# First version of the wide-and-deep recommendation kernel in raw Bass: embedding gather, split-float32r matmul layers and a streamed weight ring over four batch units

A Trainium2 kernel in raw Bass, reviewed for correctness before it was run.

## The reference

~~~python
import numpy as np
import jax
import jax.numpy as jnp
def _softmax(x, axis=-1):
    return jax.nn.softmax(x, axis=axis)
def _gelu(x):
    return jax.nn.gelu(x, approximate=True)
def _silu(x):
    return jax.nn.silu(x)
def _sigmoid(x):
    return jax.nn.sigmoid(x)
def _layernorm(x, axis=-1, eps=1e-05):
    m = jnp.mean(x, axis=axis, keepdims=True)
    v = jnp.var(x, axis=axis, keepdims=True)
    return (x - m) / jnp.sqrt(v + eps)
def _scatter_add(tgt, idx, src, axis=0):
    return tgt.at[idx].add(src)
def _segment_sum(src, seg, n):
    return jax.ops.segment_sum(src, seg, n)
kernel_name = 'mk_rec_standalone_d1_rec_r8_7264b7'
def setup_inputs(seed: int=0):
    np.random.seed(seed)
    _w = jnp.asarray
    def _rec_inputs():
        import jax
        import jax.numpy as jnp
        _rk = jax.random.key(seed)
        r_numerical_features = 8.7408e-05 + 1.0001 * jax.random.normal(jax.random.fold_in(_rk, 1), (2048, 13), jnp.float32)
        r_cat_features = jnp.stack([jax.random.randint(jax.random.fold_in(jax.random.fold_in(_rk, 2), 0), (2048,), 4, 99994, jnp.int32), jax.random.randint(jax.random.fold_in(jax.random.fold_in(_rk, 2), 1), (2048,), 0, 99999, jnp.int32), jax.random.randint(jax.random.fold_in(jax.random.fold_in(_rk, 2), 2), (2048,), 1, 99998, jnp.int32), jax.random.randint(jax.random.fold_in(jax.random.fold_in(_rk, 2), 3), (2048,), 2, 99995, jnp.int32), jax.random.randint(jax.random.fold_in(jax.random.fold_in(_rk, 2), 4), (2048,), 0, 99999, jnp.int32), jax.random.randint(jax.random.fold_in(jax.random.fold_in(_rk, 2), 5), (2048,), 4, 12500, jnp.int32), jax.random.randint(jax.random.fold_in(jax.random.fold_in(_rk, 2), 6), (2048,), 0, 99999, jnp.int32), jax.random.randint(jax.random.fold_in(jax.random.fold_in(_rk, 2), 7), (2048,), 0, 99993, jnp.int32), jax.random.randint(jax.random.fold_in(jax.random.fold_in(_rk, 2), 8), (2048,), 2, 99998, jnp.int32), jax.random.randint(jax.random.fold_in(jax.random.fold_in(_rk, 2), 9), (2048,), 2, 12500, jnp.int32), jax.random.randint(jax.random.fold_in(jax.random.fold_in(_rk, 2), 10), (2048,), 2, 12500, jnp.int32), jax.random.randint(jax.random.fold_in(jax.random.fold_in(_rk, 2), 11), (2048,), 2, 99998, jnp.int32), jax.random.randint(jax.random.fold_in(jax.random.fold_in(_rk, 2), 12), (2048,), 1, 99995, jnp.int32), jax.random.randint(jax.random.fold_in(jax.random.fold_in(_rk, 2), 13), (2048,), 5, 12500, jnp.int32), jax.random.randint(jax.random.fold_in(jax.random.fold_in(_rk, 2), 14), (2048,), 8, 12500, jnp.int32), jax.random.randint(jax.random.fold_in(jax.random.fold_in(_rk, 2), 15), (2048,), 0, 99999, jnp.int32), jax.random.randint(jax.random.fold_in(jax.random.fold_in(_rk, 2), 16), (2048,), 9, 99999, jnp.int32), jax.random.randint(jax.random.fold_in(jax.random.fold_in(_rk, 2), 17), (2048,), 2, 99998, jnp.int32), jax.random.randint(jax.random.fold_in(jax.random.fold_in(_rk, 2), 18), (2048,), 3, 12500, jnp.int32), jax.random.randint(jax.random.fold_in(jax.random.fold_in(_rk, 2), 19), (2048,), 6, 99997, jnp.int32), jax.random.randint(jax.random.fold_in(jax.random.fold_in(_rk, 2), 20), (2048,), 5, 12500, jnp.int32), jax.random.randint(jax.random.fold_in(jax.random.fold_in(_rk, 2), 21), (2048,), 0, 99999, jnp.int32), jax.random.randint(jax.random.fold_in(jax.random.fold_in(_rk, 2), 22), (2048,), 1, 12500, jnp.int32), jax.random.randint(jax.random.fold_in(jax.random.fold_in(_rk, 2), 23), (2048,), 4, 99999, jnp.int32), jax.random.randint(jax.random.fold_in(jax.random.fold_in(_rk, 2), 24), (2048,), 0, 99997, jnp.int32), jax.random.randint(jax.random.fold_in(jax.random.fold_in(_rk, 2), 25), (2048,), 3, 12500, jnp.int32)], axis=0)
        return (r_numerical_features, r_cat_features)
    r_numerical_features, r_cat_features = _rec_inputs()
    def _L0_rec_setup():
        import jax, jax.numpy as jnp
        import numpy as np
        NUM_TABLES = 26
        VOCAB = 12500
        EMB_DIM = 64
        BATCH = 4096
        NUM_NUMERICAL = 13
        DEEP_UNITS = [1024, 1024, 512, 256, 1]
        key = jax.random.key(seed)
        ks = jax.random.split(key, 16)
        inp = {}
        inp['numerical_features'] = jax.random.normal(ks[0], (BATCH, NUM_NUMERICAL), dtype=jnp.float32)
        inp['cat_features'] = jax.random.randint(ks[1], (NUM_TABLES, BATCH), 0, VOCAB, dtype=jnp.int32)
        inp['emb_tables'] = jax.random.normal(ks[2], (NUM_TABLES, VOCAB, EMB_DIM), dtype=jnp.float32) * 0.05
        in_dim = NUM_NUMERICAL + NUM_TABLES * EMB_DIM
        inp['w_wide'] = jax.random.normal(ks[3], (in_dim, 1), dtype=jnp.float32) * (1.0 / np.sqrt(in_dim))
        inp['b_wide'] = jnp.zeros((1,), dtype=jnp.float32)
        dims = [in_dim] + DEEP_UNITS
        for i in range(len(DEEP_UNITS)):
            inp[f'w{i}'] = jax.random.normal(ks[4 + i], (dims[i], dims[i + 1]), dtype=jnp.float32) * (1.0 / np.sqrt(dims[i]))
            inp[f'b{i}'] = jnp.zeros((dims[i + 1],), dtype=jnp.float32)
        return inp
    _L0_rec_all = _L0_rec_setup()
    _L0_rec_in = {k: v for k, v in _L0_rec_all.items() if k in ('emb_tables', 'w_wide', 'b_wide', 'w0', 'b0', 'w1', 'b1', 'w2', 'b2', 'w3', 'b3', 'w4', 'b4')}
    del _L0_rec_all
    return {'r_numerical_features': r_numerical_features, 'r_cat_features': r_cat_features, 'L0_rec_emb_tables': _L0_rec_in['emb_tables'], 'L0_rec_w_wide': _L0_rec_in['w_wide'], 'L0_rec_b_wide': _L0_rec_in['b_wide'], 'L0_rec_w0': _L0_rec_in['w0'], 'L0_rec_b0': _L0_rec_in['b0'], 'L0_rec_w1': _L0_rec_in['w1'], 'L0_rec_b1': _L0_rec_in['b1'], 'L0_rec_w2': _L0_rec_in['w2'], 'L0_rec_b2': _L0_rec_in['b2'], 'L0_rec_w3': _L0_rec_in['w3'], 'L0_rec_b3': _L0_rec_in['b3'], 'L0_rec_w4': _L0_rec_in['w4'], 'L0_rec_b4': _L0_rec_in['b4']}
def reference(r_numerical_features, r_cat_features, L0_rec_emb_tables, L0_rec_w_wide, L0_rec_b_wide, L0_rec_w0, L0_rec_b0, L0_rec_w1, L0_rec_b1, L0_rec_w2, L0_rec_b2, L0_rec_w3, L0_rec_b3, L0_rec_w4, L0_rec_b4):
    import jax
    import jax.numpy as jnp
    def _L0_rec_ref(numerical_features, cat_features, emb_tables, w_wide, b_wide, w0, b0, w1, b1, w2, b2, w3, b3, w4, b4):
        import jax, jax.numpy as jnp
        import numpy as np
        NUM_TABLES = 26
        VOCAB = 12500
        EMB_DIM = 64
        BATCH = 4096
        NUM_NUMERICAL = 13
        DEEP_UNITS = [1024, 1024, 512, 256, 1]
        table_ids = jnp.arange(NUM_TABLES)[:, None]
        emb = emb_tables[table_ids, cat_features]
        emb_flat = jnp.transpose(emb, (1, 0, 2)).reshape(emb.shape[1], NUM_TABLES * EMB_DIM)
        x = jnp.concatenate([numerical_features, emb_flat], axis=1)
        linear_out = jax.nn.relu(x @ w_wide + b_wide)
        h = x
        for w, b in ((w0, b0), (w1, b1), (w2, b2), (w3, b3)):
            h = jax.nn.relu(h @ w + b)
        dnn_out = h @ w4 + b4
        return jax.nn.sigmoid(dnn_out + linear_out)
    y = _L0_rec_ref(r_numerical_features, r_cat_features, L0_rec_emb_tables, L0_rec_w_wide, L0_rec_b_wide, L0_rec_w0, L0_rec_b0, L0_rec_w1, L0_rec_b1, L0_rec_w2, L0_rec_b2, L0_rec_w3, L0_rec_b3, L0_rec_w4, L0_rec_b4)
    return y
_drawn_inputs = setup_inputs
def setup_inputs(seed=0):
    import zlib
    import numpy as np
    out = dict(_drawn_inputs(seed))
    spreads = {'L0_rec_b0': (0.0, 0.8),
     'L0_rec_b1': (0.0, 0.571),
     'L0_rec_b2': (0.0, 0.321),
     'L0_rec_b3': (0.0, 2.0)}
    factors = {'L0_rec_emb_tables': 4.665,
     'L0_rec_w0': 5.392,
     'L0_rec_w1': 5.933,
     'L0_rec_w3': 6.642,
     'L0_rec_w_wide': 4.164}
    for name, (base, spread) in spreads.items():
        noise = np.random.default_rng([zlib.crc32(name.encode()), seed]).standard_normal(out[name].shape)
        drawn = base * np.exp(spread * noise) if base else spread * noise
        out[name] = jnp.asarray(drawn.astype(out[name].dtype))
    for name, factor in factors.items():
        out[name] = (out[name] * factor).astype(out[name].dtype)
    return out
~~~

## The kernel

A first version; none has passed the check yet.

The kernel computes the whole wide-and-deep forward pass for 2048 samples in four units of 512, with activations kept transposed so that each hidden layer's output feeds the next hidden layer as the moving operand. Embedding rows are gathered by indirect DMA, turned in 32x32 blocks on VectorE, and split with the weights into high and low float32r parts, so three fast products stand in for one fp32 product. Weights stream through a four-slot ring, the wide branch accumulates on VectorE, and the next unit's input preparation overlaps the current unit's later layers. All ordering is by hand-counted semaphores.

~~~python
import concourse.bass as bass
import concourse.mybir as mybir
from contextlib import ExitStack
F32 = mybir.dt.float32
F32R = mybir.dt.float32r
I32 = mybir.dt.int32
ALU = mybir.AluOpType
ACT = mybir.ActivationFunctionType
P = 128
BATCH = 2048
TABLES, VOCAB, EMB = 26, 12500, 64
NUM = 13
UNITS = [512, 512, 512, 512]
UNIT = max(UNITS)
BLK = 32
G = P // BLK
QF = TABLES // G
Q = QF + 1
KT0 = TABLES * EMB // P
D0, D1, D2, D3 = 1024, 1024, 512, 256
M0, M1, M2, M3 = D0 // P, D1 // P, D2 // P, D3 // P
WS = 4
XS = 2
HS = 4
ST1, ST2 = KT0, KT0 + M0
STREAM = ST2 + M1 // 2
SPLIT = M0 + M1 + M2
TILES = SPLIT + M3
ADDS = KT0 + 1
SUBS = BATCH // P
C0, C6 = BATCH // BLK, BATCH // (2 * BLK)
NB = M0 + M1 + M2 + M3
COL_W4, COL_WW, COL_WN, COL_BW, COL_B4 = NB, NB + M3, NB + M3 + KT0, NB + M3 + KT0 + 1, NB + M3 + KT0 + 2
COL_AT = COL_B4 + 1
COLS = COL_AT + 2
def uses(s):
    return len(range(s, STREAM, WS))
def build(nc, num_t, cat, emb, w0e, w0n, w1, w2, w3, params, out):
    ctx = ExitStack()
    with ctx:
        def sb(name, shape, dt=F32):
            return ctx.enter_context(nc.sbuf_tensor(name, shape, dt))
        def sem(name):
            return ctx.enter_context(nc.semaphore(name))
        par = sb("par", [P, COLS])
        ones = sb("ones", [P, 1])
        cat_in = sb("cat_in", [P, QF * C0 + C6], I32)
        idx = sb("idx", [P, QF * C0 + C6], I32)
        idx_now = sb("idx_now", [P, QF * UNIT // BLK + UNIT // (2 * BLK)], I32)
        rows = [sb(f"rows{q}", [P, UNIT // BLK if q < QF else UNIT // (2 * BLK), EMB]) for q in range(Q)]
        turned = sb("turned", [P, 2, UNIT])
        cat_f, wrap = turned[:, 0, 0:QF * C0 + C6], turned[:, 1, 0:QF * C0 + C6]
        last_x = sb("last_x", [P, UNIT])
        x_h = sb("x_h", [P, XS, 2, UNIT], F32R)
        x_l = sb("x_l", [P, XS, 2, UNIT], F32R)
        num_in = sb("num_in", [NUM, UNIT])
        num_x = sb("num_x", [P, UNIT], F32R)
        num_w = sb("num_w", [P, D0], F32R)
        wide = sb("wide", [P, UNIT])
        wide_all = sb("wide_all", [P, UNIT])
        w_in = sb("w_in", [P, WS, D0])
        w_h = sb("w_h", [P, WS, D0], F32R)
        w_l = sb("w_l", [P, WS, D0], F32R)
        w3_h = sb("w3_h", [P, M2, D3], F32R)
        w3_l = sb("w3_l", [P, M2, D3], F32R)
        h_f = sb("h_f", [P, HS, UNIT])
        even_h = sb("even_h", [P, M0, UNIT], F32R)
        even_l = sb("even_l", [P, M0, UNIT], F32R)
        odd_h = sb("odd_h", [P, M1, UNIT], F32R)
        odd_l = sb("odd_l", [P, M1, UNIT], F32R)
        relu_w = sb("relu_w", [P, UNIT // P])
        logit = sb("logit", [P, UNIT // P])
        prob = sb("prob", [P, SUBS])
        bank = [ctx.enter_context(nc.psum_tensor(f"bank{m}", [P, 512], F32)) for m in range(8)]
        LAST = bank[6]
        params_here, cat_here = sem("params_here"), sem("cat_here")
        w3_here, wn_here = sem("w3_here"), sem("wn_here")
        num_here = sem("num_here")
        w_here = [sem(f"w_here{s}") for s in range(WS)]
        rows_here = [sem(f"rows_here{q}") for q in range(Q)]
        const_set, idx_step, idx_ready, idx_copied = sem("const_set"), sem("idx_step"), sem("idx_ready"), sem("idx_copied")
        fixed_hi, fixed_lo = sem("fixed_hi"), sem("fixed_lo")
        rows_free, rows_turned, last_placed = sem("rows_free"), sem("rows_turned"), sem("last_placed")
        x_hi, x_split = sem("x_hi"), sem("x_split")
        num_hi, num_split = sem("num_hi"), sem("num_split")
        wide_added, wide_copied = sem("wide_added"), sem("wide_copied")
        w_hi, w_split, w_used = sem("w_hi"), sem("w_split"), sem("w_used")
        summed, relu_done, h_hi, h_split = sem("summed"), sem("relu_done"), sem("h_hi"), sem("h_split")
        logits_done, wide_relu, logits_read, probs_done = sem("logits_done"), sem("wide_relu"), sem("logits_read"), sem("probs_done")
        stored = sem("stored")
        block = ctx.enter_context(nc.Block())
        def wait(eng, s, value):
            if not (isinstance(value, int) and value <= 0):
                eng.wait_ge(s, value)
        ends = {ST1 - 1: M0, ST2 - 1: M0 + M1, STREAM - 1: SPLIT}
        USED = STREAM - len(ends)
        def wait_used(eng, u, kt):
            if kt in ends:
                eng.wait_ge(summed, TILES * u + ends[kt])
            else:
                eng.wait_ge(w_used, USED * u + kt + 1 - sum(e < kt for e in ends))
        def raw(ap):
            return ap.bitcast(F32)
        wn_in = h_f[0:NUM, 0:2, :].rearrange("p s n -> p (s n)")
        w3_in = h_f[:, 2:4, :].rearrange("p s n -> p (s n)").rearrange("p (k n) -> p k n", k=M2)
        @block.sync
        def _(sp):
            sp.dma_start(cat_in[:], cat).then_inc(cat_here, 16)
            sp.dma_start(par[:], params).then_inc(params_here, 16)
            sp.dma_start(wn_in, w0n).then_inc(wn_here, 16)
            sp.dma_start(num_in[:], num_t[:, 0:UNIT]).then_inc(num_here, 16)
            sp.dma_start(w3_in, w3.rearrange("(k p) n -> p k n", p=P)).then_inc(w3_here, 16)
            def stream(u, more):
                for kt in range(STREAM):
                    if kt < WS:
                        wait(sp, w_split, STREAM * u)
                    else:
                        sp.wait_ge(w_split, STREAM * u + kt + 1 - WS)
                    to = w_in[:, kt % WS, :]
                    if kt < ST1:
                        src = w0e[kt]
                    elif kt < ST2:
                        src = w1[(kt - ST1) * P:(kt - ST1 + 1) * P, :]
                    else:
                        to = to.rearrange("p (k n) -> p k n", k=2)
                        src = w2.rearrange("(j k p) n -> j p k n", k=2, p=P)[kt - ST2]
                    sp.dma_start(to, src).then_inc(w_here[kt % WS], 16)
                    if more and kt == ST1:
                        sp.wait_ge(num_split, u + 1)
                        sp.dma_start(num_in[:], num_t[:, bass.ts(u + 1, UNIT)]).then_inc(num_here, 16)
            with sp.Fori(0, len(UNITS) - 1) as u:
                stream(u, True)
            stream(len(UNITS) - 1, False)
            sp.wait_ge(probs_done, len(UNITS))
            sp.dma_start(out, prob[:]).then_inc(stored, 16)
            sp.wait_ge(stored, 16)
        @block.gpsimd
        def _(pool):
            pool.memset(ones[:], 1.0).then_inc(const_set, 1)
            pool.memset(raw(num_w[:]), 0.0)
            pool.memset(raw(num_x[:]), 0.0).then_inc(const_set, 1)
            def gather(u, index, index_last):
                for q in range(Q):
                    if not isinstance(u, int):
                        pool.wait_ge(rows_turned, Q * u + q + 1 - Q)
                        pool.sem_inc(rows_free, 1)
                    for c in range(UNIT // BLK if q < QF else UNIT // (2 * BLK)):
                        at = index(q, c) if q < QF else index_last(c)
                        pool.indirect_dma_start(
                            rows[q][:, c, :], None, emb, bass.IndirectOffsetOnAxis(ap=at, axis=0)).then_inc(rows_here[q], 16)
            pool.wait_ge(idx_ready, 1)
            gather(0, lambda q, c: idx[:, q * C0 + c:q * C0 + c + 1],
                   lambda c: idx[:, QF * C0 + c:QF * C0 + c + 1])
            n, n6 = UNIT // BLK, UNIT // (2 * BLK)
            with pool.Fori(1, len(UNITS)) as u:
                for q in range(Q):
                    pool.wait_ge(rows_here[q], 16 * (n if q < QF else n6) * u)
                pool.tensor_copy(idx_now[:, 0:QF * n].rearrange("p (q c) -> p q c", q=QF),
                                 idx[:, 0:QF * C0].rearrange("p (q c) -> p q c", q=QF)[:, :, bass.ts(u, n)])
                pool.tensor_copy(idx_now[:, QF * n:QF * n + n6],
                                 idx[:, QF * C0:QF * C0 + C6][:, bass.ts(u, n6)]).then_inc(idx_copied, 1)
                pool.wait_ge(idx_copied, u)
                gather(u, lambda q, c: idx_now[:, q * n + c:q * n + c + 1],
                       lambda c: idx_now[:, QF * n + c:QF * n + c + 1])
        @block.scalar
        def _(act):
            def split_w(u, kt):
                s = kt % WS
                act.wait_ge(w_here[s], 16 * (uses(s) * u + kt // WS + 1))
                if kt >= WS:
                    wait_used(act, u, kt - WS)
                elif not (isinstance(u, int) and u == 0):
                    wait_used(act, u - 1, STREAM - 1 - (STREAM - 1 - kt) % WS)
                nc.scalar.copy(w_h[:, s, :], w_in[:, s, :]).then_inc(w_hi, 1)
            def split_x(u, q):
                act.wait_ge(rows_turned, Q * u + q + 1)
                if q == QF:
                    t6 = turned[:, 0, :].rearrange("p (b c i) -> p b c i", b=2, i=BLK)
                    x6 = last_x[:].rearrange("p (c h i) -> p c h i", h=2, i=BLK)
                    for h in range(2):
                        for b in range(2):
                            last = nc.scalar.copy(x6[64 * b:64 * b + 64, :, h, :], t6[64 * h:64 * h + 64, b, :, :])
                    last.then_inc(last_placed, 1)
                    act.wait_ge(last_placed, u + 1)
                if q >= XS:
                    wait_used(act, u, 2 * (q - XS) + 1)
                elif not (isinstance(u, int) and u == 0):
                    wait_used(act, u - 1, ST1 - 1)
                if q == QF:
                    nc.scalar.copy(x_h[:, q % XS, 0, :], last_x[:]).then_inc(x_hi, 1)
                else:
                    nc.scalar.copy(x_h[:, q % XS, :, :], turned[:]).then_inc(x_hi, 1)
            def split_num(u):
                act.wait_ge(num_here, 16 * (u + 1))
                nc.scalar.copy(num_x[0:NUM, :], num_in[:])
                nc.scalar.copy(num_x[64:64 + NUM, :], num_in[:]).then_inc(num_hi, 1)
            def evacuate(u, layer):
                t0 = (0, M0, M0 + M1, SPLIT)[layer]
                count = (M0, M1, M2, M3)[layer]
                dst = (even_h, odd_h, even_h, None)[layer]
                def relu(m):
                    t = t0 + m
                    act.wait_ge(summed, TILES * u + t + 1)
                    if layer == 3:
                        act.wait_ge(h_split, SPLIT * u + SPLIT)
                    elif t >= HS:
                        act.wait_ge(h_split, SPLIT * u + t + 1 - HS)
                    elif t < M3:
                        wait(act, logits_done, u)
                    nc.scalar.activation(h_f[:, m % HS, :], bank[m if layer < 3 else 4 + m][:], ACT.Relu,
                                         bias=par[:, t:t + 1]).then_inc(relu_done, 1)
                def hi(m):
                    act.wait_ge(relu_done, TILES * u + t0 + m + 1)
                    nc.scalar.copy(dst[:, m, :], h_f[:, m % HS, :]).then_inc(h_hi, 1)
                for m in range(count):
                    relu(m)
                    if m and layer < 3:
                        hi(m - 1)
                if layer < 3:
                    hi(count - 1)
            def start_unit(u):
                for q in range(XS):
                    split_x(u, q)
                split_num(u)
            def start_stream(u):
                for kt in range(WS):
                    split_w(u, kt)
            def unit(u, more):
                for q in range(XS, Q):
                    split_w(u, 2 * q)
                    split_w(u, 2 * q + 1)
                    split_x(u, q)
                for kt in (2 * Q, 2 * Q + 1):
                    split_w(u, kt)
                act.wait_ge(wide_added, ADDS * (u + 1))
                wait(act, logits_done, u)
                nc.scalar.copy(wide_all[:], wide[:]).then_inc(wide_copied, 1)
                evacuate(u, 0)
                for kt in range(2 * Q + 2, ST2 + 1):
                    split_w(u, kt)
                evacuate(u, 1)
                for kt in range(ST2 + 1, STREAM):
                    split_w(u, kt)
                if more:
                    start_unit(u + 1)
                evacuate(u, 2)
                if more:
                    start_stream(u + 1)
                evacuate(u, 3)
                act.wait_ge(logits_read, u + 1)
                nc.scalar.activation(prob[:, bass.ts(u, UNIT // P)], logit[:], ACT.Sigmoid,
                                     bias=par[:, COL_B4:COL_B4 + 1]).then_inc(probs_done, 1)
            act.wait_ge(w3_here, 16)
            nc.scalar.copy(w3_h[:], w3_in).then_inc(fixed_hi, 1)
            act.wait_ge(wn_here, 16)
            act.wait_ge(const_set, 2)
            nc.scalar.copy(num_w[0:NUM, :], wn_in)
            nc.scalar.copy(num_w[BLK:BLK + NUM, :], wn_in).then_inc(fixed_hi, 1)
            act.wait_ge(params_here, 16)
            start_stream(0)
            start_unit(0)
            with act.Fori(0, len(UNITS) - 1) as u:
                unit(u, True)
            unit(len(UNITS) - 1, False)
        @block.vector
        def _(dve):
            def row_numbers():
                dve.wait_ge(cat_here, 16)
                nc.vector.tensor_copy(cat_f, cat_in[:]).then_inc(idx_step, 1)
                dve.wait_ge(idx_step, 1)
                nc.vector.tensor_scalar(wrap, cat_f, 0.0, float(VOCAB), ALU.is_lt, ALU.mult).then_inc(idx_step, 1)
                dve.wait_ge(idx_step, 2)
                nc.vector.tensor_tensor(cat_f, cat_f, wrap, ALU.add).then_inc(idx_step, 1)
                dve.wait_ge(idx_step, 3)
                nc.vector.tensor_scalar(wrap, cat_f, float(VOCAB - 1), 0.0, ALU.min, ALU.max).then_inc(idx_step, 1)
                dve.wait_ge(idx_step, 4)
                dve.wait_ge(params_here, 16)
                for q in range(QF):
                    nc.vector.tensor_scalar(idx[:, q * C0:(q + 1) * C0], wrap[:, q * C0:(q + 1) * C0],
                                            par[:, COL_AT:COL_AT + 1], float(q * G * VOCAB), ALU.add, ALU.add)
                nc.vector.tensor_scalar(idx[:, QF * C0:], wrap[:, QF * C0:],
                                        par[:, COL_AT + 1:COL_AT + 2], None, ALU.add).then_inc(idx_ready, 1)
            def split_w(u, kt):
                s = kt % WS
                dve.wait_ge(w_hi, STREAM * u + kt + 1)
                nc.vector.tensor_tensor(w_l[:, s, :], w_in[:, s, :], raw(w_h[:, s, :]), ALU.subtract).then_inc(w_split, 1)
            def add_wide(u, n, x, kt):
                weight = par[:, COL_WW + kt:COL_WW + kt + 1]
                if n == 0:
                    wait(dve, wide_copied, u)
                    nc.vector.tensor_scalar(wide[:], x, weight, None, ALU.mult).then_inc(wide_added, 1)
                else:
                    dve.wait_ge(wide_added, ADDS * u + n)
                    nc.vector.scalar_tensor_tensor(wide[:], x, weight, wide[:], ALU.mult, ALU.add).then_inc(wide_added, 1)
            def split_x(u, q):
                n = UNIT // BLK if q < QF else UNIT // (2 * BLK)
                dve.wait_ge(rows_here[q], 16 * n * (u + 1))
                wait(dve, x_split, Q * u + q)
                if q < QF:
                    to = turned[:].rearrange("p b (c i) -> p c b i", i=BLK)
                else:
                    to = turned[:, 0, :].rearrange("p (b c i) -> p c b i", b=2, i=BLK)
                nc.vector.transpose(to, rows[q][:].rearrange("p c (b i) -> p c b i", i=BLK)).then_inc(rows_turned, 1)
                if q < QF:
                    dve.wait_ge(rows_turned, Q * u + q + 1)
                    for b in range(2):
                        add_wide(u, 2 * q + b + (q >= XS), turned[:, b, :], 2 * q + b)
                    dve.wait_ge(x_hi, Q * u + q + 1)
                    nc.vector.tensor_tensor(x_l[:, q % XS, :, :], turned[:], raw(x_h[:, q % XS, :, :]),
                                            ALU.subtract).then_inc(x_split, 1)
                else:
                    dve.wait_ge(last_placed, u + 1)
                    add_wide(u, ADDS - 1, last_x[:], KT0 - 1)
                    dve.wait_ge(x_hi, Q * u + q + 1)
                    nc.vector.tensor_tensor(x_l[:, q % XS, 0, :], last_x[:], raw(x_h[:, q % XS, 0, :]),
                                            ALU.subtract).then_inc(x_split, 1)
            def split_num(u):
                dve.wait_ge(num_hi, u + 1)
                dve.wait_ge(wide_added, ADDS * u + 2 * XS)
                nc.vector.scalar_tensor_tensor(wide[0:NUM, :], num_in[:], par[0:NUM, COL_WN:COL_WN + 1], wide[0:NUM, :],
                                               ALU.mult, ALU.add).then_inc(wide_added, 1)
                for g in (1, 3):
                    last = nc.vector.tensor_tensor(num_x[BLK * g:BLK * g + NUM, :], num_in[:], raw(num_x[0:NUM, :]), ALU.subtract)
                last.then_inc(num_split, 1)
            def evacuate(u, layer):
                t0 = (0, M0, M0 + M1)[layer]
                hi, lo = ((even_h, even_l), (odd_h, odd_l), (even_h, even_l))[layer]
                for m in range((M0, M1, M2)[layer]):
                    dve.wait_ge(h_hi, SPLIT * u + t0 + m + 1)
                    nc.vector.tensor_tensor(lo[:, m, :], h_f[:, m % HS, :], raw(hi[:, m, :]), ALU.subtract).then_inc(h_split, 1)
            def start_unit(u):
                for q in range(XS):
                    split_x(u, q)
                split_num(u)
            def start_stream(u):
                for kt in range(WS):
                    split_w(u, kt)
            def unit(u, more):
                for q in range(XS, Q):
                    split_w(u, 2 * q)
                    split_w(u, 2 * q + 1)
                    split_x(u, q)
                for kt in (2 * Q, 2 * Q + 1):
                    split_w(u, kt)
                evacuate(u, 0)
                for kt in range(2 * Q + 2, ST2 + 1):
                    split_w(u, kt)
                evacuate(u, 1)
                for kt in range(ST2 + 1, STREAM):
                    split_w(u, kt)
                if more:
                    start_unit(u + 1)
                evacuate(u, 2)
                if more:
                    start_stream(u + 1)
                dve.wait_ge(logits_done, u + 1)
                nc.vector.tensor_scalar(relu_w[:], LAST[:, 8:8 + UNIT // P], par[:, COL_BW:COL_BW + 1], 0.0,
                                        ALU.add, ALU.max).then_inc(wide_relu, 1)
                dve.wait_ge(wide_relu, u + 1)
                nc.vector.tensor_tensor(logit[:], LAST[:, 0:UNIT // P], relu_w[:], ALU.add).then_inc(logits_read, 1)
            row_numbers()
            dve.wait_ge(fixed_hi, 1)
            nc.vector.tensor_tensor(w3_l[:], w3_in, raw(w3_h[:]), ALU.subtract).then_inc(fixed_lo, 1)
            dve.wait_ge(fixed_hi, 2)
            for g in (2, 3):
                last = nc.vector.tensor_tensor(num_w[BLK * g:BLK * g + NUM, :], wn_in, raw(num_w[0:NUM, :]), ALU.subtract)
            last.then_inc(fixed_lo, 1)
            dve.wait_ge(params_here, 16)
            start_stream(0)
            start_unit(0)
            with dve.Fori(0, len(UNITS) - 1) as u:
                unit(u, True)
            unit(len(UNITS) - 1, False)
        @block.tensor
        def _(pe):
            def products(dst, wh, wl, m, xh, xl, start, stop):
                cols = slice(m * P, (m + 1) * P)
                nc.tensor.matmul(dst, wh[:, cols], xh, start=start, stop=False)
                nc.tensor.matmul(dst, wh[:, cols], xl, start=False, stop=False)
                return nc.tensor.matmul(dst, wl[:, cols], xh, start=False, stop=stop)
            def input_tile(u, kt, s, xs, b, stop=False):
                pe.wait_ge(w_split, STREAM * u + kt + 1)
                for m in range(M0):
                    last = products(bank[m][:], w_h[:, s, :], w_l[:, s, :], m, x_h[:, xs, b, :], x_l[:, xs, b, :], False, stop)
                    if stop:
                        last.then_inc(summed, 1)
                if not stop:
                    last.then_inc(w_used, 1)
            def unit(u):
                pe.wait_ge(num_split, u + 1)
                wait(pe, relu_done, TILES * u)
                for m in range(M0):
                    if m == 6:
                        wait(pe, logits_read, u)
                    nc.tensor.matmul(bank[m][:], num_w[:, m * P:(m + 1) * P], num_x[:], start=True, stop=False)
                with pe.Fori(0, QF // 2) as j:
                    for i in range(2):
                        pe.wait_ge(x_split, Q * u + 2 * j + i + 1)
                        for b in range(2):
                            input_tile(u, 4 * j + 2 * i + b, 2 * i + b, i, b)
                pe.wait_ge(x_split, Q * (u + 1))
                input_tile(u, KT0 - 1, (KT0 - 1) % WS, QF % XS, 0, stop=True)
                for k in range(M0):
                    s = (KT0 + k) % WS
                    pe.wait_ge(w_split, STREAM * u + KT0 + k + 1)
                    pe.wait_ge(h_split, SPLIT * u + k + 1)
                    for m in range(M1):
                        if k == 0:
                            pe.wait_ge(relu_done, TILES * u + m + 1)
                        last = products(bank[m][:], w_h[:, s, :], w_l[:, s, :], m, even_h[:, k, :], even_l[:, k, :],
                                        k == 0, k == M0 - 1)
                        if k == M0 - 1:
                            last.then_inc(summed, 1)
                    if k < M0 - 1:
                        last.then_inc(w_used, 1)
                for k in range(M1):
                    s, half = (ST2 + k // 2) % WS, slice(k % 2 * D2, (k % 2 + 1) * D2)
                    pe.wait_ge(w_split, STREAM * u + ST2 + k // 2 + 1)
                    pe.wait_ge(h_split, SPLIT * u + M0 + k + 1)
                    for m in range(M2):
                        if k == 0:
                            pe.wait_ge(relu_done, TILES * u + M0 + m + 1)
                        last = products(bank[m][:], w_h[:, s, half], w_l[:, s, half], m, odd_h[:, k, :], odd_l[:, k, :],
                                        k == 0, k == M1 - 1)
                        if k == M1 - 1:
                            last.then_inc(summed, 1)
                    if k % 2 and k < M1 - 1:
                        last.then_inc(w_used, 1)
                for k in range(M2):
                    pe.wait_ge(h_split, SPLIT * u + M0 + M1 + k + 1)
                    for m in range(M3):
                        if k == 0:
                            pe.wait_ge(relu_done, TILES * u + M0 + 4 + m + 1)
                        last = products(bank[4 + m][:], w3_h[:, k, :], w3_l[:, k, :], m, even_h[:, k, :], even_l[:, k, :],
                                        k == 0, k == M2 - 1)
                        if k == M2 - 1:
                            last.then_inc(summed, 1)
                pe.wait_ge(wide_copied, u + 1)
                for c in range(UNIT // P):
                    nc.tensor.matmul(LAST[:, 8 + c:9 + c], wide_all[:, c * P:(c + 1) * P], ones[:], start=True, stop=True)
                pe.wait_ge(relu_done, TILES * u + TILES)
                for c in range(UNIT // P):
                    for k in range(M3):
                        last = nc.tensor.matmul(LAST[:, c:c + 1], h_f[:, k, c * P:(c + 1) * P], par[:, COL_W4 + k:COL_W4 + k + 1],
                                                start=k == 0, stop=k == M3 - 1)
                last.then_inc(logits_done, 1)
            pe.wait_ge(fixed_lo, 2)
            pe.wait_ge(params_here, 16)
            pe.wait_ge(const_set, 2)
            with pe.Fori(0, len(UNITS)) as u:
                unit(u)
def kernel(r_numerical_features, r_cat_features, L0_rec_emb_tables, L0_rec_w_wide, L0_rec_b_wide, L0_rec_w0, L0_rec_b0,
           L0_rec_w1, L0_rec_b1, L0_rec_w2, L0_rec_b2, L0_rec_w3, L0_rec_b3, L0_rec_w4, L0_rec_b4):
    import numpy as np
    import concourse.bacc as bacc
    from concourse.bass_utils import run_bass_kernel_spmd
    def tiles(w):
        w = w[NUM:].reshape(TABLES, 2, BLK, -1)
        full = w[:QF * G].reshape(QF, G, 2, BLK, -1).transpose(0, 2, 1, 3, 4).reshape(2 * QF, P, -1)
        last = w[QF * G:].transpose(1, 0, 2, 3).reshape(1, P, -1)
        return np.concatenate([full, last])
    def columns(v):
        return np.asarray(v).reshape(-1, P).T
    w_wide, w0 = np.asarray(L0_rec_w_wide), np.asarray(L0_rec_w0)
    table = np.arange(P).reshape(P, 1) // BLK
    first_row = np.concatenate([table, QF * G + table % 2], axis=1) * VOCAB
    w_wide_num = np.concatenate([w_wide[:NUM], np.zeros((P - NUM, 1), w_wide.dtype)])
    params = np.concatenate([
        columns(L0_rec_b0), columns(L0_rec_b1), columns(L0_rec_b2), columns(L0_rec_b3), columns(L0_rec_w4),
        tiles(w_wide)[:, :, 0].T, w_wide_num,
        np.broadcast_to(np.asarray(L0_rec_b_wide), (P, 1)), np.broadcast_to(np.asarray(L0_rec_b4), (P, 1)),
        first_row.astype(np.float32)], axis=1)
    cat = np.asarray(r_cat_features)
    cat_full = cat[:QF * G].reshape(QF, G, C0, BLK).transpose(1, 3, 0, 2).reshape(P, QF * C0)
    cat_last = cat[QF * G:].reshape(2, C6, 2, BLK).transpose(2, 0, 3, 1).reshape(P, C6)
    arrays = {
        "num_t": np.asarray(r_numerical_features).T, "cat": np.concatenate([cat_full, cat_last], axis=1),
        "emb": np.asarray(L0_rec_emb_tables).reshape(TABLES * VOCAB, EMB),
        "w0e": tiles(w0), "w0n": w0[:NUM], "w1": np.asarray(L0_rec_w1), "w2": np.asarray(L0_rec_w2),
        "w3": np.asarray(L0_rec_w3), "params": params,
    }
    arrays = {n: np.ascontiguousarray(a) for n, a in arrays.items()}
    nc = bacc.Bacc("TRN2", target_bir_lowering=False, num_devices=1)
    aps = [nc.dram_tensor(n, a.shape, mybir.dt.from_np(a.dtype), kind="ExternalInput").ap() for n, a in arrays.items()]
    out = nc.dram_tensor("probs", (P, SUBS), F32, kind="ExternalOutput").ap()
    build(nc, *aps, out)
    r = run_bass_kernel_spmd(nc, [arrays], core_ids=[0])
    return r.results[0]["probs"].T.reshape(BATCH, 1)
~~~

## The check

The check is the build for the chip, then a run in the instruction-level simulator with its race detector on. The run must end, and the outputs must be finite and agree with the reference within bounds. The ways it can end:

A. it passes
B. a data race: two accesses to the same memory (SBUF, PSUM or DRAM) that nothing orders, a PSUM bank conflict among them
C. a semaphore race: a wait that different increments can meet, or an increment or clear that is not ordered with a wait and can change what the wait sees
D. deadlock or hang: instructions wait on each other for ever, whether the build finds the cycle, the simulator stops, or the run times out
E. NaN or inf turns up in an output or on the way
F. wrong values: finite, but they differ from the reference by more than the check allows
G. a read of memory that was never written or still holds another tile's data, or an access out of bounds
H. the build refuses the kernel: no space, an operand or instruction that the hardware rules do not allow, or a check of the builder such as low-precision accumulation
I. the chip stops the program with an error

## The review, before the run

**Space.** The SBUF tensors sum to 196,524 bytes per partition, about 192 KiB, under the roughly 208 KiB usable on trn2. The eight `bank` tensors fill PSUM exactly.

**Weight ring.** Slots restart each unit, with 25 tiles over 4 slots. `uses(s)` gives 7, 6, 6, 6, so `16 * (uses(s) * u + kt // WS + 1)` is exact.
- SP reloads a slot only after `w_split` of tile kt-4. VectorE reaches that after `w_hi`, so both readers are done.
- `w_used` rises 12 (layer 0) + 7 (layer 1) + 3 (layer 2) = 22 = `USED`. Tiles 12, 20 and 24 are covered by `summed` through `ends`.
- Across units, `STREAM - 1 - (STREAM - 1 - kt) % WS` gives 24, 21, 22, 23, the last users of slots 0 to 3.

**Input slots.** `x_h` for q ≥ 2 waits on tile 2(q-2)+1. For q < 2 in a later unit it waits for all eight layer-0 sums. `x_l` follows `x_hi`. PE's `s = 2*i+b` equals kt % 4 and `xs = i` equals q % 2.

**`turned`, `last_x`.** Each transpose waits for `x_split` of the previous q, which follows ScalarE's `x_hi`. The four placing copies are closed by `last_placed` on both engines.

**Wide sum.** The adds are n = 0..3, numeric as the fifth, then 5..12 and 13: 14 = `ADDS`. `wide_copied` guards reuse of `wide`; `logits_done` guards `wide_all`.

**`h_f`.** Every t0 is a multiple of 4, so m % 4 = t % 4 and `h_split` ≥ t-3 frees the slot. Layer 3 waits for all 20 splits. Slots 0 and 1 wait for `logits_done`. The startup use as `wn_in`/`w3_in` is closed by PE's `fixed_lo` wait ahead of the first `summed`.

**PSUM.** Layers 1 to 3 rewrite a bank only after the matching `relu_done`. Bank 6 as `LAST` is covered because `h_split` 16 follows layer 1's last relu. The next unit's `m == 6` waits for `logits_read`. In `LAST`, every start clears the bank's written-bits but not its data, as the Trainium skill's PSUM page states. Each column group finishes before the next opens, so columns 0–3 and 8–11 survive.

**Gather.** Row counts are 16·16 or 16·8 per unit. The next unit's rows wait for `rows_turned`. `idx_now` is overwritten only after all earlier `rows_here` arrive. `rows_free` is never waited on and is harmless. Clamped indices reach at most 324,999, exact in fp32.

**num_x.** Unit u+1's write follows ScalarE's `summed` waits in unit u, after PE's numeric matmul. `num_in` reloads after `num_split`.

**Deadlock.** ScalarE and VectorE run the same order of splits and evacuations. Tile kt needs only tile kt-4 used, whose inputs were split earlier. Of PE's work, the input prefetch of unit u+1 (`start_unit`) needs only layer 0 of unit u, and the weight prefetch (`start_stream`) needs tiles 21 to 24 of unit u used. `logits_read` does not depend on ScalarE past `relu_done`. No cycle was found.

**Layouts.** `turned[(g,j), b, c*32+i]` holds table 4q+g, dimension 32b+j, which matches `tiles`. The last tile's (h,t,i) partitions become (b,t,j) after the copies, with batch c·64+h·32+i. The numeric tile gives all four hi/lo products. Output column u·4+c matches the final transpose.

**Uninitialised reads.** The zero rows of `num_x` and `num_w` are set before the partial writes, ordered by `const_set`. Two-input VectorE instructions start both SBUF inputs at partition 0.

**Numerics.** Three products leave only the low-by-low term, far below any plausible bound even with logits near 15. Jax clamps out-of-range indices on reads, and the kernel does the same.

**Least trusted.** Builder acceptance is the weak spot. `pool.memset(raw(num_w[:]), 0.0)` produces float32r matmul input through an F32 write, and `nc.vector.transpose` takes a four-dimensional access pattern. Many register-valued waits also rest on the builder. Nothing visible forbids any of these.

Chances: A 65, B 7, C 3, D 4, E 1, F 5, G 2, H 12, I 1.

Forecast: A.

## The result

The version passed the check.

## Why

The pass shows that the build took the kernel, that the run ended with no race reported, and that the outputs agreed with the reference. No earlier try and no run with a part left out is shown. What each line contributes is therefore read from the code, and every slip below is not run.

**Weight-slot counts.** PE signals `w_used` on 12 + 7 + 3 = 22 tiles per unit. The tiles that close a layer (12, 20, 24) signal `summed` instead. `wait_used` follows this split with `ends` and with `kt + 1 - sum(e < kt for e in ends)`. Suppose the subtraction were dropped:
- `start_stream(u + 1)` stands before `evacuate(u, 3)` in ScalarE's order. Its kt = 2, whose slot was last used by tile 22, would wait for `w_used` of 22u + 23.
- PE reaches only 22u + 22 in unit u. To go further it must finish the logits, which wait for the relus in `evacuate(u, 3)`.
- ScalarE and PE would then wait on each other for ever.

**Bank 6.** `LAST` is `bank[6]`, which layer 0 of the next unit also fills. VectorE reads it after `logits_done`. PE's other waits at the top of a unit, `num_split` and `relu_done`, can be met before that read. What orders the two is `if m == 6: wait(pe, logits_read, u)`. Without it, PE could write the bank while VectorE reads it.

**Several groups in one bank.** A starting matmul clears the written-bits of the whole bank in the quadrants it writes, but not the data. The logits loop runs c outside and k inside, so each column is finished before the next one starts. With the loops exchanged, the start of column 1 would clear column 0's bits, and column 0's second product would replace the first.

**Gather semaphores.** Each `rows_here[q]` is shared by 16 DMAs (8 for the last q). The Trainium skill's "DMA: Bandwidth & Descriptors" page warns that an intermediate count does not tell which bytes have landed. VectorE waits only for whole totals, `16 * n * (u + 1)`. The next gather into `rows[q]` begins after `rows_turned`, so two units never mix in one count. The waits on `rows_here` before the copies into `idx_now` keep offsets from changing under DMAs still in flight.

**Wide sum.** The numeric term is the fifth add, so later n carry `+ (q >= XS)`. Without that term, the adds of q = 2 to 5 would each wait for one add too few: the wait of q = 2, b = 1 could be met while q = 2, b = 0, the sixth add, is still writing `wide`.

**Borrowed memory.** `cat_f` and `wrap` lie in `turned`. The first transpose waits for gathered rows, Pool gathers only after `idx_ready`, and VectorE's last read of `wrap` carries that increment. `wn_in` and `w3_in` lie in `h_f`. PE's `fixed_lo` wait stands before any `summed`, so no relu can overwrite them early.

**Numbers.** In the four hidden layers the weights and activations are carried as high and low parts, and for all but the numeric tile three of the four products are summed, so the low-by-low product is left out. The numeric tile holds all four in its partition groups. Row numbers reach 324,999, below 2^24.

**What is not settled.** Some waits look covered twice. For example, `wait(act, logits_done, u)` precedes a relu whose `summed` wait already puts PE past the previous unit's logits. No run shows which waits are needed. The size of the numerical margin is not shown. That out-of-range category ids are clamped in the reference is only consistent with the pass.

## On a chip

The simulator pass does not show that a float32r write and a float32r matmul on a chip round so that the high and low parts recombine as closely as they did here; nothing shown states that rounding. The order of accesses rests on the semaphore waits in the code, and on an increment at the last of several instructions of one engine covering the earlier ones, rather than on timing, but no run on a chip is shown.

## The review in hindsight

The forecast was right. It rested largely on counting semaphores over a unit: 22 `w_used` increments against `USED`, 14 adds against `ADDS`, and the slot list "24, 21, 22, 23". Tracing bank 6 from layer 1's last relu to `logits_read` closed the reuse of that bank.

At least one reuse was left out. `cat_f` and `wrap` are views of `turned`, and the review treats `turned` only from one transpose to the next. The chain through `idx_ready` and `rows_here` makes it safe, but it had to be checked.

Two statements on numerics were asserted rather than worked out. "Far below any plausible bound even with logits near 15" gives no count behind the 15. "Jax clamps out-of-range indices on reads" has no support in the code. The pass agrees with both conclusions without measuring either.

The doubt about builder acceptance, 12 for H, was a fair place for what remained. The build took the F32 memset of float32r memory, the four-dimensional transpose and the register-valued waits.

## What to carry to other kernels

In a hand-synchronised kernel, write down how many times each semaphore rises per trip, and check every wait formula against that total, above all where some steps signal a different semaphore. List every view that borrows another buffer's memory, and find the chain of waits from its last read to the owner's first write. When several DMAs in flight share one semaphore, wait for their full total, and start a further DMA on it only from an engine that is ordered after that total or after the wait for it. When several accumulation groups that each open with a starting matmul share a PSUM bank and quadrant, finish each one before the next starts.
